# Moving the three-way bf16 split of the edge attributes from GpSimd to VectorE in the first layer, with a new schedule for splits and masks

A Trainium2 kernel in raw Bass, reviewed for correctness before it was run.

## The reference

~~~python
import numpy as np
import jax
import jax.numpy as jnp
def _softmax(x, axis=-1):
    return jax.nn.softmax(x, axis=axis)
def _gelu(x):
    return jax.nn.gelu(x, approximate=True)
def _silu(x):
    return jax.nn.silu(x)
def _sigmoid(x):
    return jax.nn.sigmoid(x)
def _layernorm(x, axis=-1, eps=1e-05):
    m = jnp.mean(x, axis=axis, keepdims=True)
    v = jnp.var(x, axis=axis, keepdims=True)
    return (x - m) / jnp.sqrt(v + eps)
def _scatter_add(tgt, idx, src, axis=0):
    return tgt.at[idx].add(src)
def _segment_sum(src, seg, n):
    return jax.ops.segment_sum(src, seg, n)
kernel_name = 'mk_gnn_resnorm_d1_gnn_r8_a9337d'
def setup_inputs(seed: int=0):
    np.random.seed(seed)
    _w = jnp.asarray
    def _rec_inputs():
        import jax
        import jax.numpy as jnp
        _gk = jax.random.key(seed)
        x = -0.000202 + 1 * jax.random.normal(jax.random.fold_in(_gk, 1), (12500, 64), jnp.float32)
        _s = jax.random.randint(jax.random.fold_in(_gk, 2), (100000,), 0, 12500, jnp.int32)
        _d = jax.random.randint(jax.random.fold_in(_gk, 3), (100000,), 0, 12500, jnp.int32)
        _loop = jnp.arange(12500, dtype=jnp.int32)
        src = jnp.concatenate([_s, _d, _loop])
        dst = jnp.concatenate([_d, _s, _loop])
        _o = jnp.argsort(dst, stable=True)
        src = src[_o]
        dst = dst[_o]
        edge_attr_16 = -5.3897e-05 + 0.999841 * jax.random.normal(jax.random.fold_in(_gk, 11), (212500, 16), jnp.float32)
        return (x, src, dst, edge_attr_16)
    x, src, dst, edge_attr_16 = _rec_inputs()
    def _L0_gnn_setup():
        import jax, jax.numpy as jnp
        import numpy as np
        N, E, D, ED, H, O = (12500, 200000, 64, 16, 64, 64)
        key = jax.random.key(seed)
        ks = jax.random.split(key, 8)
        fan_in = 2 * D + ED
        s = 1.0 / np.sqrt(fan_in)
        return {'x': jax.random.normal(ks[0], (N, D), dtype=jnp.float32), 'edge_attr': jax.random.normal(ks[1], (E, ED), dtype=jnp.float32), 'edge_index': jax.random.randint(ks[2], (2, E), 0, N, dtype=jnp.int32), 'W1': jax.random.normal(ks[3], (fan_in, H), dtype=jnp.float32) * s, 'b1': jnp.zeros((H,), dtype=jnp.float32), 'W2': jax.random.normal(ks[4], (2 * H + ED, H), dtype=jnp.float32) * s, 'b2': jnp.zeros((H,), dtype=jnp.float32), 'W3': jax.random.normal(ks[5], (2 * H + ED, O), dtype=jnp.float32) * s, 'b3': jnp.zeros((O,), dtype=jnp.float32)}
    _L0_gnn_all = _L0_gnn_setup()
    _L0_gnn_in = {k: v for k, v in _L0_gnn_all.items() if k in ('W1', 'b1', 'W2', 'b2', 'W3', 'b3')}
    del _L0_gnn_all
    return {'x': x, 'src': src, 'dst': dst, 'edge_attr_16': edge_attr_16, 'L0_gnn_W1': _L0_gnn_in['W1'], 'L0_gnn_b1': _L0_gnn_in['b1'], 'L0_gnn_W2': _L0_gnn_in['W2'], 'L0_gnn_b2': _L0_gnn_in['b2'], 'L0_gnn_W3': _L0_gnn_in['W3'], 'L0_gnn_b3': _L0_gnn_in['b3']}
def reference(x, src, dst, edge_attr_16, L0_gnn_W1, L0_gnn_b1, L0_gnn_W2, L0_gnn_b2, L0_gnn_W3, L0_gnn_b3):
    import jax
    import jax.numpy as jnp
    def _L0_gnn_ref(x, edge_attr, edge_index, W1, b1, W2, b2, W3, b3):
        import jax, jax.numpy as jnp
        import numpy as np
        N, E, D, ED, H, O = (12500, 200000, 64, 16, 64, 64)
        src = edge_index[0]
        dst = edge_index[1]
        n_nodes = x.shape[0]
        def conv(h, W, b):
            m = jnp.concatenate([h[dst], h[src], edge_attr], axis=1) @ W + b
            return jax.ops.segment_sum(m, dst, num_segments=n_nodes)
        h = jax.nn.relu(conv(x, W1, b1))
        h = jax.nn.relu(conv(h, W2, b2))
        return conv(h, W3, b3)
    edge_index = jnp.stack([src, dst])
    x = _layernorm(x + _L0_gnn_ref(x, edge_attr_16, edge_index, L0_gnn_W1, L0_gnn_b1, L0_gnn_W2, L0_gnn_b2, L0_gnn_W3, L0_gnn_b3), axis=-1)
    return x
_drawn_inputs = setup_inputs
def setup_inputs(seed=0):
    import zlib
    import numpy as np
    out = dict(_drawn_inputs(seed))
    spreads = {'L0_gnn_b1': (0.0, 0.1), 'L0_gnn_b2': (0.0, 0.577), 'L0_gnn_b3': (0.0, 0.8)}
    factors = {}
    for name, (base, spread) in spreads.items():
        noise = np.random.default_rng([zlib.crc32(name.encode()), seed]).standard_normal(out[name].shape)
        drawn = base * np.exp(spread * noise) if base else spread * noise
        out[name] = jnp.asarray(drawn.astype(out[name].dtype))
    for name, factor in factors.items():
        out[name] = (out[name] * factor).astype(out[name].dtype)
    return out
~~~

## The kernel before

This version passed the check below.

Parts that the change does not touch are left out, as marked.

~~~python
import concourse.bass as bass
from concourse import mybir
from contextlib import ExitStack
def gnn_kernel(nc, x, src, dst, edge_attr, weights, out):
    fp32 = mybir.dt.float32
    bf16 = mybir.dt.bfloat16
    fp16 = mybir.dt.float16
    fp8 = mybir.dt.float8e4
    i32 = mybir.dt.int32
    u8 = mybir.dt.uint8
    ALU = mybir.AluOpType
    ACT = mybir.ActivationFunctionType
    X = mybir.AxisListType.X
    N, D = x.shape
    E, ED = edge_attr.shape
    P = nc.NUM_PARTITIONS
    LAYERS = len(weights)
    L = 125
    TILES = N // L
    T = 4
    B = T * L
    BATCHES = TILES // T
    W = 5
    CHUNKS = B // W
    ALL_CHUNKS = N // W
    KEYS = TILES * W
    COLS = KEYS + W
    assert TILES * L == N and CHUNKS == TILES and BATCHES * T == TILES
    FAR = 125
    DENSE = B - FAR
    NEAR = 5
    GW = DENSE // NEAR
    BUILDS = DENSE // W
    PIECES = 5
    SPAN = BATCHES // PIECES
    RUN = L // SPAN
    PIECE = BUILDS // RUN
    LISTS = PIECES * PIECE
    assert PIECES * SPAN == BATCHES and RUN * SPAN == L and PIECE * RUN == BUILDS
    COLUMNS = (TILES + 1) * DENSE
    BLOCK = -(-COLUMNS // 4) * 4
    PIECE_AT = [0, 16, 24, 32, 40]
    WORDS = TILES * DENSE // 2
    PAUSES = [0, 6, 12]
    QUARTERS = [0, 24, 50, 74, TILES]
    J = 11
    FJ = 18
    ROWS = [0, 112, L]
    PER_BATCH = NEAR + 1
    GROUPS = BATCHES * PER_BATCH
    GROUP_CHUNKS = GW // W
    GROUP = P * J
    FAR_GROUP = P * FJ
    STEPS = E // P
    TABLE = -(-(STEPS + 1) // 4) * 4
    TABLE_Q = TABLE // 4
    BANK = 512
    assert TABLE_Q <= BANK and COLS <= BANK and E % P and NEAR * GROUP_CHUNKS * W == DENSE
    PARTS = 3
    EXACT = 87.0
    ROUND = 12582912.0
    EPS = 1e-5
    DMA = 16
    LOWS = 5
    KEY_RING = 7
    RING = 4
    BUILD = 5
    AROWS = 3 * ED + 1
    OWN = D + AROWS
    UNIT = 10
    UNITS = TILES // UNIT
    SUM_AFTER = [1, 3, 4, 6, 8, 9]
    FIRST_MASK_AT = 5
    MASK_AT = [BUILDS * u // UNITS + 3 for u in SUM_AFTER[0:NEAR]]
    FAR_MASK_AT = [18, 42, 57]
    NODES_AT = [63, 66, 68, 70, 72]
    GATHERS = [FJ * k // NEAR for k in range(NEAR + 1)]
    FAR_PIECE = FJ // len(FAR_MASK_AT)
    assert FAR_PIECE * len(FAR_MASK_AT) == FJ
    assert BUILDS % LOWS == 0 and len(SUM_AFTER) == PER_BATCH and NODES_AT[-1] < BUILDS
    S = D + ED + 1
    rows_d = [nc.dram_tensor(f"rows_{n}", (BATCHES, L, T, D), fp32).ap() for n in range(1, LAYERS)]
    feats = [x] + [nc.dram_tensor(f"feats_{n}", (N, D), fp32).ap() for n in range(1, LAYERS)]
    counts = nc.dram_tensor("counts", (BATCHES, L, WORDS), bf16).ap()
    parts_d = [nc.dram_tensor(f"parts_{n}", (N, PARTS * D), bf16).ap() for n in range(LAYERS)]
    attr_sums = nc.dram_tensor("attr_sums", (BATCHES, AROWS, B), fp32).ap()
    starts_d = nc.dram_tensor("starts", (L * LISTS,), fp32).ap()
    far_starts_d = nc.dram_tensor("far_starts", (BATCHES,), fp32).ap()
    slow_acc = nc.dram_tensor("slow_acc", (N, S), fp32).ap()
    ctx = ExitStack()
    with ctx:
        def sb(name, shape, dt=fp32):
            return ctx.enter_context(nc.sbuf_tensor(name, shape, dt))
        def sem(name):
            return ctx.enter_context(nc.semaphore(name))
        parts_flat = sb("parts", [P, 2 * TILES * PARTS * D], bf16)
        parts = parts_flat[:, :].rearrange("p (k t a d) -> p k t a d", k=2, t=TILES, a=PARTS)
        blocks_flat = sb("blocks", [P, 2 * BLOCK], fp8)
        blocks = blocks_flat[:, :].rearrange("p (k c) -> p k c", k=2)[:, :, 0:COLUMNS].rearrange("p k (t s) -> p k t s", s=DENSE)
        block_words = blocks_flat[:, :].bitcast(bf16).rearrange("p (k c) -> p k c", k=2)
        block_codes = blocks_flat[:, :].bitcast(u8).rearrange("p (k c) -> p k c", k=2)[:, :, TILES * DENSE:COLUMNS]
        SLOT = T * PARTS * D
        second = parts_flat[:, TILES * PARTS * D:2 * TILES * PARTS * D]
        slots = second.bitcast(fp32).rearrange("p (b c) -> p b c", b=BATCHES)
        keys = slots[:, :, 0:BUILDS]
        lows = second.rearrange("p (b c) -> p b c", b=BATCHES)[:, :, 2 * BUILDS:3 * BUILDS]
        x_stage = slots[0:L, :, SLOT // 2 - T * D:SLOT // 2].rearrange("p b (t d) -> p b t d", d=D)
        assert 3 * BUILDS <= SLOT - 2 * T * D
        from_one = sb("from_one", [P, KEYS], fp16)
        ident = sb("ident", [P, P])
# ... lines 111 to 113 left out
        masks = sb("masks", [P, 2, J, GW], bf16)
        attr_stage = sb("attr_stage", [P, RING, FJ * ED])
        attr_parts = sb("attr_parts", [P, 2, FJ, AROWS + 1], bf16)
        dst_stage = sb("dst_stage", [P, RING, J], i32)
        group_start = sb("group_start", [1, GROUPS], i32)
        far_rows = sb("far_rows", [P, 2, FJ, PARTS * D], bf16)
        far_masks = sb("far_masks", [P, 2, FJ, FAR], fp8)
        far_src = sb("far_src", [P, BATCHES, FJ], i32)
        far_dst = sb("far_dst", [P, BATCHES, FJ], i32)
        w_src = [sb(f"w_src{n}", [2 * D, D]) for n in range(LAYERS)]
        w_own = [sb(f"w_own{n}", [OWN, D]) for n in range(LAYERS)]
# ... lines 125 to 170 left out
        ps = ctx.enter_context(nc.psum_tensor("ps", [P, 8, BANK], fp32))
# ... lines 172 to 247 left out
        ALL = LAYERS * BATCHES
        LAST = (LAYERS - 1) * BATCHES
        def slow_buf(at, width, dt=fp32, rows=P):
            return blocks_flat[0:rows, at * 4:(at + width) * 4].bitcast(dt)
        ZERO = TILES * S
# ... lines 253 to 261 left out
        AT = ZERO + 3 * S + 2 * P + 3
# ... lines 263 to 277 left out
        TURNS = STEPS + 1
        LEFT_OVER = E - STEPS * P
# ... lines 280 to 300 left out
        slow_tile_seen = sem("slow_tile_seen")
        def slow_turns(engine, layer, turn):
            turn(0, layer * TURNS, P)
            with engine.Fori(1, STEPS) as i:
                turn(i, i + layer * TURNS, P)
            turn(STEPS, layer * TURNS + STEPS, LEFT_OVER)
        def slow_sp(sp):
            sp.wait_ge(slow_cleared, 1)
            for layer, (w, b) in enumerate(weights):
                if layer:
                    sp.wait_ge(slow_stored, (layer * TILES + 1) * DMA)
                sp.dma_start(slow_w[0:D + ED, :], w[D:2 * D + ED, :]).then_inc(slow_w_loaded, DMA)
                sp.dma_start(slow_w[D + ED:S, :], b.rearrange("(a d) -> a d", a=1)).then_inc(slow_w_loaded, DMA)
                sp.dma_start(slow_acc.rearrange("(p t) c -> p (t c)", p=L), slow_zero).then_inc(slow_zeroed, DMA)
                def turn(i, n, count):
                    if not isinstance(i, int) or i:
                        sp.wait_ge(slow_scattered[layer], i * DMA)
# ... lines 318 to 335 left out
            sp.wait_ge(slow_stored, (LAYERS * TILES + 1) * DMA)
        def slow_pool(pool):
            for layer in range(LAYERS):
                pool.wait_ge(slow_zeroed, (layer + 1) * DMA)
                def turn(i, n, count):
                    for loaded in slow_loaded[layer]:
                        pool.wait_ge(loaded, (i + 1) * DMA)
                    pool.sem_inc(slow_seen, 1)
                    nc.gpsimd.indirect_dma_start(
                        slow_rows[0:count, 0:D], None, feats[layer],
                        bass.IndirectOffsetOnAxis(ap=slow_src[0:count, 0:1], axis=0)).then_inc(slow_gathered[layer], DMA)
                    nc.gpsimd.indirect_dma_start(
                        slow_old[0:count, :], None, slow_acc,
                        bass.IndirectOffsetOnAxis(ap=slow_dst[0:count, 0:1], axis=0)).then_inc(slow_gathered[layer], DMA)
                    pool.wait_ge(slow_new_ready, n + 1)
                    pool.sem_inc(slow_seen, 1)
                    nc.gpsimd.indirect_dma_start(
# ... lines 353 to 360 left out
        def slow_dve(dve):
# ... lines 362 to 364 left out
            for layer in range(LAYERS):
                def turn(i, n, count):
                    dve.wait_ge(slow_loaded[layer][1], (i + 1) * DMA)
                    nc.vector.tensor_copy(slow_dst_f[0:count, :], slow_dst[0:count, :])
# ... lines 369 to 404 left out
        def slow_pe(pe):
            for layer in range(LAYERS):
                def turn(i, n, count):
                    pe.wait_ge(slow_dst_ready, n + 1)
                    nc.tensor.matmul(slow_turn_ps[:, 0:count], slow_wide[0:count, :], ident[0:count, 0:count],
# ... lines 410 to 472 left out
        def start_of(engine, n):
            size = GROUP if n % PER_BATCH < NEAR else FAR_GROUP
            return engine.value_load(group_start[0:1, n:n + 1], min_val=0, max_val=E - size)
        def landed_of(n):
            return sum(2 if m % PER_BATCH < NEAR else 1 for m in range(n % RING, n + 1, RING)) * DMA
        def masked_of(n):
# ... lines 479 to 485 left out
        def _(sp):
# ... lines 487 to 494 left out
            for n, (w, b) in enumerate(weights):
# ... lines 496 to 499 left out
                for part in range(PARTS):
                    sp.dma_start(w_own[n][D + part * ED:D + (part + 1) * ED, :], w[2 * D:2 * D + ED, :]).then_inc(w_loaded, DMA)
            def load_block(g, q):
                b = g % BATCHES
# ... lines 504 to 536 left out
            def load_group(n):
                s = n % RING
                if n >= RING:
                    sp.wait_ge(attr_split, (n - RING + 1) * PARTS)
                    sp.wait_ge(masked, masked_of(n - RING))
                start = start_of(sp, n)
                b, k = divmod(n, PER_BATCH)
                size, js = (GROUP, J) if k < NEAR else (FAR_GROUP, FJ)
                sp.dma_start(attr_stage[:, s, 0:js * ED], edge_attr[bass.ds(start, size), :].rearrange("(p j) c -> p (j c)", j=js)
                             ).then_inc(attr_landed[s], DMA)
                if k < NEAR:
                    sp.dma_start(dst_stage[:, s, :], dst[bass.ds(start, size)].rearrange("(p j) -> p j", j=js)
                                 ).then_inc(attr_landed[s], DMA)
            def load_far(b):
                start = start_of(sp, b * PER_BATCH + NEAR)
# ... lines 552 to 586 left out
            with sp.If(worse > 0):
                slow_sp(sp)
        @block.gpsimd
        def _(pool):
            nc.gpsimd.iota(first_node[:, 0:LISTS].rearrange("p (i l) -> p i l", l=PIECE), pattern=[[SPAN * B, PIECES], [RUN * W, PIECE]],
                           base=0, channel_multiplier=W, allow_small_or_imprecise_dtypes=True).then_inc(consts_ready, 1)
            nc.gpsimd.iota(first_node[0:BATCHES, LISTS:LISTS + 1], pattern=[[0, 1]], base=DENSE, channel_multiplier=B,
                           allow_small_or_imprecise_dtypes=True).then_inc(consts_ready, 1)
            nc.gpsimd.iota(run_of, pattern=[[0, 1]], base=0, channel_multiplier=1,
                           allow_small_or_imprecise_dtypes=True).then_inc(consts_ready, 1)
            nc.gpsimd.iota(from_one[:, :], pattern=[[1, KEYS]], base=1, channel_multiplier=0,
                           allow_small_or_imprecise_dtypes=True).then_inc(consts_ready, 1)
            nc.gpsimd.memset(ident[:, :], 0.0).then_inc(consts_ready, 1)
            pool.wait_ge(consts_ready, 5)
            nc.gpsimd.affine_select(out=ident[:, :], in_=ident[:, :], compare_op=ALU.not_equal, fill=1.0,
                                    base=0, pattern=[[-1, P]], channel_multiplier=1).then_inc(consts_ready, 1)
            def one_by_one(edges):
                return edges.rearrange("(e a) -> e a", a=1)
            def gather_window(edges, into, k, rows, landed):
                nc.gpsimd.indirect_dma_start(
                    into[0:rows, k, :], None, one_by_one(edges),
                    bass.IndirectOffsetOnAxis(ap=base_ints[0:rows, k:k + 1], axis=0)).then_inc(landed, DMA)
            for i in range(PIECES):
                pool.wait_ge(bases_ready, i + 1)
                for k in range(i * PIECE, (i + 1) * PIECE):
                    gather_window(dst, dst_w, k, L, dst_landed[i])
                for k in range(i * PIECE, (i + 1) * PIECE):
                    gather_window(src, src_w, k, L, src_landed[i])
            gather_window(dst, dst_w, LISTS, BATCHES, far_window_landed)
            def gather_rows(g, j):
                layer = g // BATCHES
                if j == 0:
                    if layer == 0:
                        pool.wait_ge(far_src_loaded[g % 2], (g // 2 + 1) * DMA)
                    if g % BATCHES <= 1:
                        pool.wait_ge(parts_stored[layer], (2 * BATCHES if layer else 2) * DMA)
                    if g >= 2:
                        pool.wait_ge(far_summed, g - 1)
                nc.gpsimd.indirect_dma_start(
                    far_rows[:, g % 2, j, :], None, parts_d[layer],
                    bass.IndirectOffsetOnAxis(ap=far_src[:, g % BATCHES, j:j + 1], axis=0)).then_inc(far_landed[g % 2], DMA)
            rests = [0]
            def rest():
                nc.gpsimd.tensor_scalar(attr_stage[:, 3, 0:256], attr_stage[:, 1, 0:256], 1.0, None, ALU.mult
                                        ).then_inc(rested, 1)
                rests[0] += 1
                pool.wait_ge(rested, rests[0])
            def gather_batch(g):
                for j in range(FJ):
                    if j in PAUSES:
                        rest()
                    gather_rows(g, j)
            def split_attr(n):
                s, turn = n % RING, n % 2
                pool.wait_ge(attr_landed[s], landed_of(n))
                if n >= 2:
                    pool.wait_ge(attr_summed, n - 1)
                js = J if n % PER_BATCH < NEAR else FJ
                values = attr_stage[:, s, 0:js * ED].rearrange("p (j c) -> p j c", c=ED)
                into = [attr_parts[:, turn, 0:js, part * ED:(part + 1) * ED] for part in range(PARTS)]
                nc.gpsimd.tensor_copy(into[0], values).then_inc(attr_split, 1)
                pool.wait_ge(attr_split, n * PARTS + 1)
                nc.gpsimd.tensor_tensor(values, values, into[0], ALU.subtract).then_inc(attr_left, 1)
                pool.wait_ge(attr_left, n + 1)
                nc.gpsimd.tensor_copy(into[1], values).then_inc(attr_split, 1)
                pool.wait_ge(attr_split, n * PARTS + 2)
                nc.gpsimd.tensor_tensor(into[2], values, into[1], ALU.subtract).then_inc(attr_split, 1)
            for g in range(BATCHES):
                for k in range(PER_BATCH):
                    split_attr(g * PER_BATCH + k)
                    if k < NEAR:
                        for j in range(GATHERS[k], GATHERS[k + 1]):
                            gather_rows(g, j)
            for g in range(BATCHES, ALL):
                if g % BATCHES == 0:
                    gather_batch(g)
                if (g + 1) % BATCHES:
                    gather_batch(g + 1)
            pool.wait_ge(bad_ready, 1)
            worse = pool.value_load(bad[0:1, 0:1], min_val=0, max_val=1)
            with pool.If(worse > 0):
                slow_pool(pool)
        @block.scalar
        def _(act):
            act.wait_ge(table_spread, 1)
            nc.scalar.copy(table_rows.rearrange("p (q c) -> p q c", q=4), table_ps).then_inc(table_kept, 1)
            def x_part(part):
                return parts[0:L, 0, :, part, :].rearrange("p (b t) d -> p b t d", t=T)
            def keep_keys(i):
                for which, into in enumerate((keys, lows)):
                    act.wait_ge(keys_turned, 2 * i + which + 1)
                    nc.scalar.copy(into[:, i * SPAN:(i + 1) * SPAN, :].rearrange("p b (l r) -> p l b r", r=RUN),
                                   ps[:, 6 + which, 0:PIECE * L].rearrange("p (l b r) -> p l b r", l=PIECE, b=SPAN)
                                   ).then_inc(keys_kept, 1)
            keep_keys(0)
            act.wait_ge(x_staged, T * DMA)
            nc.scalar.copy(x_part(0), x_stage).then_inc(x_hi, 1)
            def keep_counts(b, n):
                c = b * BUILDS + n
                if n == 0 and b == 1:
                    act.wait_ge(starts_stored, 2 * DMA)
                if n == 0 and b >= 2:
                    act.wait_ge(counts_stored[b % 2], b // 2 * 2 * DMA)
                    act.wait_ge(applied, b - 1)
                    act.wait_ge(often_seen, b - 1)
                act.wait_ge(built, c + 1)
# ... lines 693 to 695 left out
            def store_counts(b):
                act.wait_ge(kept, (b + 1) * BUILDS)
                for r in range(2):
                    rows = slice(ROWS[r], ROWS[r + 1])
# ... lines 700 to 716 left out
            for g in range(-1, BATCHES):
                for n in range(BUILDS):
                    if g == -1:
                        if n == 4:
                            act.wait_ge(x_left, 1)
                            nc.scalar.copy(x_part(1), x_stage).then_inc(x_mid, 1)
                        elif n and n in PIECE_AT:
                            keep_keys(PIECE_AT.index(n))
                    if g >= 1 and n == 20:
# ... lines 726 to 763 left out
        def _(dve):
# ... lines 765 to 825 left out
            def give_starts():
# ... lines 827 to 829 left out
                ordered(nc.vector.scalar_tensor_tensor(out=starts[:, 0:LISTS], in0=coarse[:, 0:LISTS], scalar=float(2 * P),
                                                       in1=rest_of[:, 0:LISTS], op0=ALU.add, op1=ALU.subtract))
                nc.vector.scalar_tensor_tensor(out=starts[0:BATCHES, lists], in0=coarse[0:BATCHES, lists], scalar=float(2 * P),
                                               in1=rest_of[0:BATCHES, lists], op0=ALU.add, op1=ALU.subtract
                                               ).then_inc(starts_ready, 1)
            def place_groups():
                dve.wait_ge(start_row_loaded, PER_BATCH * DMA)
                ordered(nc.vector.tensor_tensor(group_len, start_row[:, 1:GROUPS + 1], start_row[:, 0:GROUPS], ALU.subtract))
                far_len = group_len.rearrange("a (b k) -> a b k", k=PER_BATCH)[:, :, NEAR:PER_BATCH]
                far_start = start_row[:, 0:GROUPS].rearrange("a (b k) -> a b k", k=PER_BATCH)[:, :, NEAR:PER_BATCH]
                ordered(nc.vector.tensor_scalar(far_len, far_len, float(GROUP - FAR_GROUP), None, ALU.add))
                ordered(nc.vector.tensor_reduce(flags[:, 2:3], group_len, axis=X, op=ALU.max))
                ordered(nc.vector.tensor_scalar(far_start, far_start, float(E - FAR_GROUP), None, ALU.min))
                nc.vector.tensor_scalar(group_start[:, :], start_row[:, 0:GROUPS], float(E - GROUP), None, ALU.min
                                        ).then_inc(group_start_ready, 1)
                nc.vector.tensor_scalar(flags[:, 2:3], flags[:, 2:3], float(GROUP) + 0.5, None, ALU.is_ge)
            def x_part(part):
                return parts[0:L, 0, :, part, :].rearrange("p (b t) d -> p b t d", t=T)
            def set_up(n):
                if n == 0:
                    piece_bases(3)
                elif n == 1:
                    dve.wait_ge(x_hi, 1)
                    nc.vector.tensor_tensor(x_stage, x_stage, x_part(0), ALU.subtract).then_inc(x_left, 1)
                elif n == 4:
                    find_bases([LISTS], BATCHES)
                    ordered(nc.vector.engine_nop())
                    piece_bases(4)
                elif n == 10:
                    dve.wait_ge(x_mid, 1)
                    nc.vector.tensor_tensor(x_part(2), x_stage, x_part(1), ALU.subtract).then_inc(x_split, 1)
                elif n in PIECE_AT:
                    sort_out(PIECE_AT.index(n))
                elif n == PIECE_AT[-1] + 1:
                    give_starts()
                elif n == 60:
                    place_groups()
            for i in range(3):
                piece_bases(i)
            sort_out(0)
            def make_low(b, n):
                m = (b * BUILDS + n) // LOWS
                if n == 0 and b % SPAN == 0:
                    dve.wait_ge(keys_kept, 2 * (b // SPAN + 1))
                if m >= 2:
                    dve.wait_ge(built, (m - 1) * LOWS)
                nc.vector.tensor_tensor(
                    is_low[:, m % 2, :, :],
                    from_one[:, 0:L].rearrange("p (a l) -> p a l", a=1).to_broadcast([P, LOWS, L]),
                    lows[:, b, n:n + LOWS].rearrange("p (c a) -> p c a", a=1).to_broadcast([P, LOWS, L]),
                    ALU.is_equal)
            def make_key(b, n):
                c = b * BUILDS + n
                if c >= KEY_RING:
                    dve.wait_ge(built, c - KEY_RING + 1)
                nc.vector.tensor_scalar(is_key[:, c % KEY_RING, 0:KEYS], from_one[:, :], keys[:, b, n:n + 1],
                                        None, ALU.is_equal).then_inc(keyed, 1)
            def make_mask(b, k):
                n = b * PER_BATCH + k
                if n >= 2:
                    dve.wait_ge(attr_summed, n - 1)
                dve.wait_ge(attr_landed[n % RING], landed_of(n))
                nc.vector.scalar_tensor_tensor(
                    out=masks[:, n % 2, :, :],
                    in0=dst_stage[:, n % RING, :].rearrange("p (j a) -> p j a", a=1).to_broadcast([P, J, GW]),
                    scalar=float(b * B + k * GW - 1),
                    in1=from_one[:, 0:GW].rearrange("p (a n) -> p a n", a=1).to_broadcast([P, J, GW]),
                    op0=ALU.subtract, op1=ALU.is_equal).then_inc(masked, 1)
            def make_far_masks(g, js=slice(0, FJ)):
                b = g % BATCHES
                if js.start == 0:
                    if g < BATCHES:
                        dve.wait_ge(far_dst_loaded[g % 2], (g // 2 + 1) * DMA)
                    if g >= 2:
                        dve.wait_ge(far_summed, g - 1)
                shape = [P, js.stop - js.start, FAR]
                nc.vector.scalar_tensor_tensor(
                    out=far_masks[:, g % 2, js, :],
                    in0=far_dst[:, b, js].rearrange("p (j a) -> p j a", a=1).to_broadcast(shape),
                    scalar=float(b * B + DENSE - 1),
                    in1=from_one[:, 0:FAR].rearrange("p (a n) -> p a n", a=1).to_broadcast(shape),
                    op0=ALU.subtract, op1=ALU.is_equal, saturate=False).then_inc(far_masked, 1)
            def keep_acc(g):
                dve.wait_ge(far_summed, g + 1)
                if g:
                    dve.wait_ge(conv_ready, g)
                nc.vector.tensor_copy(acc_sb, acc_ps(g, slice(0, B))).then_inc(acc_kept, 1)
            def keep_attr(b):
                dve.wait_ge(attr_summed, (b + 1) * PER_BATCH)
                if b >= 2:
                    dve.wait_ge(attr_stored[b % 2], b // 2 * DMA)
# ... lines 921 to 927 left out
            def look(b):
                dve.wait_ge(kept, (b + 1) * BUILDS)
                nc.vector.tensor_reduce(often[:, b:b + 1], block_codes[0:L, b % 2, :], axis=X, op=ALU.max
                                        ).then_inc(often_seen, 1)
            def high_of(b):
                return [parts[0:L, 1, b * T:(b + 1) * T, k, :] for k in range(PARTS)]
            def step(ins):
                ins.then_inc(dve_step, 1)
# ... lines 936 to 945 left out
            def node_rests(g):
                dve.wait_ge(dve_step, steps[0])
                step(nc.vector.scalar_tensor_tensor(out=left[:, :, :], in0=z[:, :, :], scalar=0.0, in1=high_of(g)[0],
                                                    op0=ALU.max, op1=ALU.subtract))
            def node_mids(g):
                dve.wait_ge(dve_step, steps[0])
                step(nc.vector.tensor_copy(high_of(g)[1], left[:, :, :]))
            def node_lows(g):
                dve.wait_ge(dve_step, steps[0])
                nc.vector.tensor_tensor(high_of(g)[2], left[:, :, :], high_of(g)[1], ALU.subtract).then_inc(parts_ready, 1)
            def make_nodes(g):
                layer, b = divmod(g, BATCHES)
                dve.wait_ge(conv_ready, g + 1)
                if g:
                    dve.wait_ge(*((parts_ready, g) if g <= LAST else (nodes_ready, g)))
                if 1 <= g <= LAST:
                    dve.wait_ge(nodes_ready, g)
                nc.vector.tensor_copy(z[:, :, :], z_ps).then_inc(conv_taken, 1)
                dve.wait_ge(conv_taken, g + 1)
                if layer < LAYERS - 1:
                    to = [parts[0:L, (layer + 1) % 2, b * T:(b + 1) * T, k, :] for k in range(PARTS)]
                    ordered(nc.vector.tensor_scalar(to[0], z[:, :, :], 0.0, None, ALU.max))
                    ordered(nc.vector.scalar_tensor_tensor(out=left[:, :, :], in0=z[:, :, :], scalar=0.0, in1=to[0],
                                                           op0=ALU.max, op1=ALU.subtract))
                    ordered(nc.vector.tensor_copy(to[1], left[:, :, :]))
                    nc.vector.tensor_tensor(to[2], left[:, :, :], to[1], ALU.subtract).then_inc(parts_ready, 1)
                    return
                n = g - LAST
                dve.wait_ge(x_loaded[g % 2], (n // 2 + 1) * 2 * DMA)
                ordered(nc.vector.tensor_tensor(z[:, :, :], z[:, :, :], x_rows[:, g % 2, :, :], ALU.add))
                ordered(nc.vector.tensor_reduce(mean[:, :], z[:, :, :], axis=X, op=ALU.add))
                ordered(nc.vector.scalar_tensor_tensor(out=z[:, :, :], in0=per_node(mean[:, :]), scalar=-1.0 / D,
                                                       in1=z[:, :, :], op0=ALU.mult, op1=ALU.add))
                ordered(nc.vector.tensor_tensor(left[:, :, :], z[:, :, :], z[:, :, :], ALU.mult))
                nc.vector.tensor_reduce(var[:, :], left[:, :, :], axis=X, op=ALU.add).then_inc(var_ready, 1)
                dve.wait_ge(std_ready, n + 1)
                ordered(nc.vector.reciprocal(rstd[:, :], std[:, :]))
                dve.wait_ge(nodes_stored[g % 2], g // 2 * 2 * DMA)
                nc.vector.tensor_tensor(node_rows[:, g % 2, :, :], z[:, :, :], per_node(rstd[:, :]), ALU.mult
                                        ).then_inc(nodes_ready, 1)
            def find_bad():
                ordered(nc.vector.tensor_reduce(flag_rows[:, 1:2], deg[:, :], axis=X, op=ALU.add))
                nc.vector.tensor_reduce(flag_rows[:, 3:4], deg[:, :].rearrange("p (b t) -> p b t", t=T)[:, :, T - 1], axis=X, op=ALU.add)
                ordered(nc.vector.tensor_reduce(flag_rows[:, 4:5], found_of[:, :], axis=X, op=ALU.add))
                ordered(nc.vector.tensor_tensor(flag_rows[:, 5:6], flag_rows[:, 1:2], flag_rows[:, 3:4], ALU.subtract))
                nc.vector.tensor_tensor(flag_rows[:, 2:3], flag_rows[:, 5:6], flag_rows[:, 4:5], ALU.subtract)
                nc.vector.tensor_reduce(flag_rows[:, 0:1], often[:, :], axis=X, op=ALU.max).then_inc(flags_ready, 1)
                dve.wait_ge(flags_turned, 1)
                nc.vector.tensor_reduce(flags[:, 0:1], flag_ps[:, 0:L], axis=X, op=ALU.max)
                nc.vector.tensor_scalar(flags[:, 1:2], flag_ps[:, L:L + 1], float(E) - 0.5, None, ALU.is_lt)
                ordered(nc.vector.tensor_scalar(flags[:, 3:4], flag_ps[:, L + 1:L + 2], 0.5, None, ALU.is_ge))
                ordered(nc.vector.tensor_scalar(flags[:, 0:1], flags[:, 0:1], EXACT + 0.5, None, ALU.is_ge))
                ordered(nc.vector.tensor_reduce(flags[:, 4:5], flags[:, 0:4], axis=X, op=ALU.max))
                nc.vector.tensor_copy(bad[:, :], flags[:, 4:5]).then_inc(bad_ready, 1)
            for g in range(-1, BATCHES):
                for n in range(BUILDS):
                    if g == -1:
                        set_up(n)
                    if g + 1 < BATCHES:
                        if n % LOWS == 0:
                            make_low(g + 1, n)
                        make_key(g + 1, n)
                    if g >= 0:
                        if n == FIRST_MASK_AT:
                            make_mask(g, 0)
                            look(g)
                        elif n in MASK_AT[1:NEAR]:
                            make_mask(g, MASK_AT.index(n))
                        elif n in FAR_MASK_AT:
                            piece = FAR_MASK_AT.index(n)
                            make_far_masks(g, slice(piece * FAR_PIECE, (piece + 1) * FAR_PIECE))
                    if g >= 1:
                        if n == FIRST_MASK_AT:
                            keep_acc(g - 1)
                        elif n == 7:
                            keep_attr(g - 1)
                        elif n == 12:
                            keep_deg(g - 1)
                        elif n == 32:
                            keep_h(g - 1)
                        elif n == NODES_AT[0]:
                            take_nodes(g - 1)
                        elif n == NODES_AT[1]:
                            node_highs(g - 1)
                        elif n == NODES_AT[2]:
                            node_rests(g - 1)
                        elif n == NODES_AT[3]:
                            node_mids(g - 1)
                        elif n == NODES_AT[4]:
                            node_lows(g - 1)
            keep_attr(BATCHES - 1)
            keep_acc(BATCHES - 1)
            keep_deg(BATCHES - 1)
            keep_h(BATCHES - 1)
            make_far_masks(BATCHES)
            make_nodes(BATCHES - 1)
            find_bad()
# ... lines 1043 to 1052 left out
        def _(pe):
# ... lines 1054 to 1069 left out
            turn_keys(0)
            pe.wait_ge(w_loaded, (4 + PARTS) * LAYERS * DMA)
            def build_chunk(b, n):
                c = b * BUILDS + n
# ... lines 1074 to 1080 left out
            def apply_wide(g, t):
                layer, b = divmod(g, BATCHES)
                if t == 0:
                    if layer == 0:
                        pe.wait_ge(kept, (b + 1) * BUILDS)
                        if b == 0:
                            pe.wait_ge(x_split, 1)
# ... lines 1088 to 1090 left out
                    if g >= 1:
                        pe.wait_ge(acc_kept, g if g <= BATCHES else g - 1)
                if layer and b == 0 and t == TILES - T:
                    pe.wait_ge(parts_ready, g)
                if layer and t in QUARTERS:
                    pe.wait_ge(block_loaded[g % 2][QUARTERS.index(t)], loads_of(g) * 2 * DMA)
                nc.tensor.matmul(acc_ps(g), parts[0:L, layer % 2, t, 0:2, :].rearrange("p k d -> p (k d)"),
                                 blocks[0:L, g % 2, t, :], start=(t == 0), stop=False)
# ... lines 1099 to 1105 left out
            def sum_attr(b, k):
                group = b * PER_BATCH + k
                if k < NEAR:
                    pe.wait_ge(masked, b * NEAR + k + 1)
                else:
                    pe.wait_ge(far_masked, far_masked_of(b))
                pe.wait_ge(attr_split, (group + 1) * PARTS)
                if k == 0 and b:
                    pe.wait_ge(attr_kept, b)
# ... lines 1115 to 1118 left out
                for j in range(js):
                    last = nc.tensor.matmul(attr_ps[:, at], attr_parts[:, group % 2, j, 0:AROWS], mask[:, j, :],
                                            start=(j == 0), stop=(j == js - 1))
                last.then_inc(attr_summed, 1)
            def sum_far(g):
                at = slice(DENSE, B)
                pe.wait_ge(far_masked, far_masked_of(g))
                pe.wait_ge(far_landed[g % 2], (g // 2 + 1) * FJ * DMA)
                for j in range(FJ):
                    nc.tensor.matmul(acc_ps(g, at), far_rows[:, g % 2, j, 0:2 * D], far_masks[:, g % 2, j, :],
# ... lines 1129 to 1243 left out
_INS = ["x", "src", "dst", "edge_attr_16", "L0_gnn_W1", "L0_gnn_b1", "L0_gnn_W2", "L0_gnn_b2",
        "L0_gnn_W3", "L0_gnn_b3"]
def kernel(**inputs):
# ... lines 1247 to 1252 left out
    for name in _INS:
        a = _np.ascontiguousarray(inputs[name])
        arrays[f"in_{name}"] = a
        aps[name] = nc.dram_tensor(f"in_{name}", a.shape, _mybir.dt.from_np(a.dtype), kind="ExternalInput").ap()
    out = nc.dram_tensor("out_0", inputs["x"].shape, _mybir.dt.float32, kind="ExternalOutput").ap()
# ... lines 1258 to 1262 left out
~~~

## The change

In the first layer, GpSimd both issued the far-row gathers and split each staged group of fp32 edge attributes into three bf16 parts. The change hands the split to VectorE as four small steps per group, spread over consecutive build slots by `SPLIT_AT`. `MASK_AT` and `FAR_MASK_AT` are retimed to fit between them. GpSimd then only issues gathers, and waits once for all splits before its later `rest()` calls reuse `attr_stage`.

~~~diff
--- before.py
+++ after.py
@@ -70,12 +70,12 @@
     UNIT = 10
     UNITS = TILES // UNIT
     SUM_AFTER = [1, 3, 4, 6, 8, 9]
     FIRST_MASK_AT = 5
-    MASK_AT = [BUILDS * u // UNITS + 3 for u in SUM_AFTER[0:NEAR]]
-    FAR_MASK_AT = [18, 42, 57]
+    MASK_AT = [FIRST_MASK_AT, 19, 28, 42, 54]
+    FAR_MASK_AT = [9, 30, 51]
+    SPLIT_AT = [1, 13, 22, 36, 45, 58]
     NODES_AT = [63, 66, 68, 70, 72]
-    GATHERS = [FJ * k // NEAR for k in range(NEAR + 1)]
     FAR_PIECE = FJ // len(FAR_MASK_AT)
     assert FAR_PIECE * len(FAR_MASK_AT) == FJ
     assert BUILDS % LOWS == 0 and len(SUM_AFTER) == PER_BATCH and NODES_AT[-1] < BUILDS
     S = D + ED + 1
@@ -635,29 +635,12 @@
                 for j in range(FJ):
                     if j in PAUSES:
                         rest()
                     gather_rows(g, j)
-            def split_attr(n):
-                s, turn = n % RING, n % 2
-                pool.wait_ge(attr_landed[s], landed_of(n))
-                if n >= 2:
-                    pool.wait_ge(attr_summed, n - 1)
-                js = J if n % PER_BATCH < NEAR else FJ
-                values = attr_stage[:, s, 0:js * ED].rearrange("p (j c) -> p j c", c=ED)
-                into = [attr_parts[:, turn, 0:js, part * ED:(part + 1) * ED] for part in range(PARTS)]
-                nc.gpsimd.tensor_copy(into[0], values).then_inc(attr_split, 1)
-                pool.wait_ge(attr_split, n * PARTS + 1)
-                nc.gpsimd.tensor_tensor(values, values, into[0], ALU.subtract).then_inc(attr_left, 1)
-                pool.wait_ge(attr_left, n + 1)
-                nc.gpsimd.tensor_copy(into[1], values).then_inc(attr_split, 1)
-                pool.wait_ge(attr_split, n * PARTS + 2)
-                nc.gpsimd.tensor_tensor(into[2], values, into[1], ALU.subtract).then_inc(attr_split, 1)
             for g in range(BATCHES):
-                for k in range(PER_BATCH):
-                    split_attr(g * PER_BATCH + k)
-                    if k < NEAR:
-                        for j in range(GATHERS[k], GATHERS[k + 1]):
-                            gather_rows(g, j)
+                for j in range(FJ):
+                    gather_rows(g, j)
+            pool.wait_ge(attr_split, GROUPS * PARTS)
             for g in range(BATCHES, ALL):
                 if g % BATCHES == 0:
                     gather_batch(g)
                 if (g + 1) % BATCHES:
@@ -883,8 +866,29 @@
                 if c >= KEY_RING:
                     dve.wait_ge(built, c - KEY_RING + 1)
                 nc.vector.tensor_scalar(is_key[:, c % KEY_RING, 0:KEYS], from_one[:, :], keys[:, b, n:n + 1],
                                         None, ALU.is_equal).then_inc(keyed, 1)
+            def split_high(n):
+                s = n % RING
+                dve.wait_ge(attr_landed[s], landed_of(n))
+                if n >= 2:
+                    dve.wait_ge(attr_summed, n - 1)
+                nc.vector.tensor_copy(attr_part(n, 0), attr_values(n)).then_inc(attr_split, 1)
+            def split_left(n):
+                dve.wait_ge(attr_split, n * PARTS + 1)
+                nc.vector.tensor_tensor(attr_values(n), attr_values(n), attr_part(n, 0), ALU.subtract).then_inc(attr_left, 1)
+            def split_mid(n):
+                dve.wait_ge(attr_left, n + 1)
+                nc.vector.tensor_copy(attr_part(n, 1), attr_values(n)).then_inc(attr_split, 1)
+            def split_low(n):
+                dve.wait_ge(attr_split, n * PARTS + 2)
+                nc.vector.tensor_tensor(attr_part(n, 2), attr_values(n), attr_part(n, 1), ALU.subtract).then_inc(attr_split, 1)
+            def attr_values(n):
+                js = J if n % PER_BATCH < NEAR else FJ
+                return attr_stage[:, n % RING, 0:js * ED].rearrange("p (j c) -> p j c", c=ED)
+            def attr_part(n, part):
+                js = J if n % PER_BATCH < NEAR else FJ
+                return attr_parts[:, n % 2, 0:js, part * ED:(part + 1) * ED]
             def make_mask(b, k):
                 n = b * PER_BATCH + k
                 if n >= 2:
                     dve.wait_ge(attr_summed, n - 1)
@@ -1005,8 +1009,16 @@
                         if n % LOWS == 0:
                             make_low(g + 1, n)
                         make_key(g + 1, n)
                     if g >= 0:
+                        if n in SPLIT_AT:
+                            split_high(g * PER_BATCH + SPLIT_AT.index(n))
+                        elif n - 1 in SPLIT_AT:
+                            split_left(g * PER_BATCH + SPLIT_AT.index(n - 1))
+                        elif n - 2 in SPLIT_AT:
+                            split_mid(g * PER_BATCH + SPLIT_AT.index(n - 2))
+                        elif n - 3 in SPLIT_AT:
+                            split_low(g * PER_BATCH + SPLIT_AT.index(n - 3))
                         if n == FIRST_MASK_AT:
                             make_mask(g, 0)
                             look(g)
                         elif n in MASK_AT[1:NEAR]:
~~~

## The check

The check is the build for the chip, then a run in the instruction-level simulator with its race detector on. The run must end, and the outputs must be finite and agree with the reference within bounds. The ways it can end:

A. it passes
B. a data race: two accesses to the same memory (SBUF, PSUM or DRAM) that nothing orders, a PSUM bank conflict among them
C. a semaphore race: a wait that different increments can meet, or an increment or clear that is not ordered with a wait and can change what the wait sees
D. deadlock or hang: instructions wait on each other for ever, whether the build finds the cycle, the simulator stops, or the run times out
E. NaN or inf turns up in an output or on the way
F. wrong values: finite, but they differ from the reference by more than the check allows
G. a read of memory that was never written or still holds another tile's data, or an access out of bounds
H. the build refuses the kernel: no space, an operand or instruction that the hardware rules do not allow, or a check of the builder such as low-precision accumulation
I. the chip stops the program with an error

## The review, before the run

**Split chain on VectorE.** The four steps of group n run at slots s, s+1, s+2 and s+3, with s in [1, 13, 22, 36, 45, 58]. Runs end at 4, 16, 25, 39, 48 and 61, so no two groups overlap and the if/elif ladder drops none.
- Program order alone does not make a same-engine read-after-write safe (the Trainium skill, "VectorE: DVE Perf Modes").
- Each dependent step waits: `attr_split >= n * PARTS + 1`, `attr_left >= n + 1`, `attr_split >= n * PARTS + 2`.
- One engine now makes 3 × 150 = 450 increments, which equals the new GpSimd wait `GROUPS * PARTS`.

**attr_stage.** SP writes it, and VectorE reads it and subtracts in place after `attr_landed[s] >= landed_of(n)`. SP reloads a slot only after `attr_split >= (n - RING + 1) * PARTS` and `masked`. Both VectorE waits on that landing semaphore therefore precede its next increments. `rest()` touches slots 1 and 3 only after all 450 increments. Safe.

**attr_parts and masks.** `split_high` waits `attr_summed >= n - 1`, which frees the half read by group n-2. PE waits `(group + 1) * PARTS`. Mask order and counts are unchanged. Safe.

**far_masks.** The first piece moves from slot 18 to slot 9. `keep_acc(g-1)` at 5 and `keep_attr(g-1)` at 7 have already seen the sums of earlier batches. The explicit `far_summed` wait remains. Safe.

**Deadlock between VectorE and PE.** The key ring lets VectorE run at most to slot built + 6. If PE sums group k after unit `SUM_AFTER[k]`, it has built at most 15, 30, 37, 52, 67 and 75.
- The splits and masks PE needs are issued by slots 5, 19, 28, 42, 54 and 61, all within reach.
- In reverse, the splits at 22, 36, 45 and 58 need groups 0 to 3 summed, at 15, 30, 37 and 52 builds. Those keys are already issued.
- The splits at 1 and 13 need groups 4 and 5 of the previous batch. No cycle.

**Deadlock through SP.** Loads of groups 6g+4 and 6g+5 unblock after slots 5 and 19 and are needed at 45 and 58. `load_far(b)` must already precede `load_group(6b+5)`, because the old far mask at 18 came before mask 1 at 25. The new slot 9 still follows split 0 and mask 0. VectorE now blocks at 58 on a landing that only GpSimd awaited before. An SP wait on a late node step (slots 63 to 72) placed ahead of that load would now hang. The SP loop is not shown, but such an order would be odd.

**far_src_loaded, the least trusted place.** Two semaphores alternate by batch, and only GpSimd waits on them. With two DMAs in flight on one semaphore, a wait for the first one's count can pass before the first has landed (the Trainium skill, "DMA: Bandwidth & Descriptors"). Formerly GpSimd's own `attr_split` increments carried its wait back to SP.
- The path is now gather, `far_landed`, `sum_far(g)`, `far_summed`, `keep_acc(g)` at slot 5 of batch g+1, then split 1 of batch g+1 at slots 13 to 16, then SP.
- SP observes that at `load_group(6(g+1)+5)`. If `load_far(g+2)` follows all loads of batch g+1, as a plain per-batch loop gives, it is ordered.
- If it is prefetched inside batch g+1, before that load, this path does not order it. The data cannot collide, since `far_src` has a column block per batch.

**Gathers without breaks.** All 18 now go out in a row. `far_rows` reuse is still held by `far_summed >= g - 1`. `rest()` waits only for its own operation and never drained the DMA queue, so two batches outstanding is not new.

**Operands and numerics.** The mixed fp32/bf16 subtract matches the existing `x_stage` split. Operands are in SBUF and start at partition 0. Arithmetic and shapes are unchanged. The helpers are closures called after their definition. `GATHERS` has no other visible use.

Chances: A 0.66, B 0.04, C 0.13, D 0.10, E 0.01, F 0.02, G 0.01, H 0.02, I 0.01.

Forecast: A

## The result

The version passed the check. It also gave the right result on a Trainium2 chip.

## An earlier try

An earlier version of this change failed with a data race:

~~~text
RaceCondition: Single-core race (core 0)
READ(attr_stage) without proper synchronization with prior op WRITE(attr_stage) that updates attr_landed1 to 976, but this READ only waited on attr_landed1 >= 960. The prior op is SDMA packets on HWDGE queue of SP (qSPDynamicHW) engines 0,1,2,3,4,5,6,7,8,9,10,11,12,13,14,15 (#514 on engine 0).
Prior Instruction I-3359 :  SP DMACopy out=[dt.float32@attr_stage_set+288:[[1152, 128], [1, 176]], R64[SP_bcreg0_lo:SP_bcreg0_hi]] in=[dt.float32@in_edge_attr_16_set:R[SP_tmp_3357][[176, 128], [1, 176]], R64[SP_bcreg0_lo:SP_bcreg0_hi]] queue=qSPDynamicHW mode=Copy oob_is_err=True cce_op=AluOpType.bypass single_packet=False ant_dge_precooked=True  update:S[attr_landed1]+=16
Current Instruction I-5971 :  PL TensorScalarPtr out=[dt.float32@attr_stage_set+864:[[1152, 128], [1, 256]]] in=[dt.float32@attr_stage_set+288:[[1152, 128], [1, 256]], 1] op0=AluOpType.mult reverse0=False op1=AluOpType.bypass reverse1=False apply_transpose=False is_tensor_scalar_addr=False is_scalar_tensor_tensor=False is_tensor_tensor_scan=False negate_second_output=False  update:S[rested]++1
~~~

From that version to this one:

~~~diff
--- before.py
+++ after.py
@@ -633,18 +633,19 @@
                 pool.wait_ge(rested, rests[0])
             def gather_batch(g):
                 for j in range(FJ):
                     if j in PAUSES:
                         rest()
                     gather_rows(g, j)
             for g in range(BATCHES):
                 for j in range(FJ):
                     gather_rows(g, j)
+            pool.wait_ge(attr_split, GROUPS * PARTS)
             for g in range(BATCHES, ALL):
                 if g % BATCHES == 0:
                     gather_batch(g)
                 if (g + 1) % BATCHES:
                     gather_batch(g + 1)
             pool.wait_ge(bad_ready, 1)
             worse = pool.value_load(bad[0:1, 0:1], min_val=0, max_val=1)
             with pool.If(worse > 0):
                 slow_pool(pool)
~~~

## Why

**GpSimd's `rest()` on `attr_stage`: the place that decided it.** `rest()` reads slot 1 and writes slot 3 of `attr_stage`. Before the change, GpSimd ran `split_attr` itself, so it had waited on every landing before its first `rest()`. Moving the split to VectorE took that order away.

The earlier try had the same kernel without `pool.wait_ge(attr_split, GROUPS * PARTS)`, and the detector reported the race on slot 1.
- Its message says the read "only waited on attr_landed1 >= 960", while the write "updates attr_landed1 to 976".
- Slot 1 holds groups 1, 5, 9 and so on. Their DMA counts repeat 2, 1, 2, so groups 1 to 141 give 60 DMAs, which is 960.
- The value 976 is the first DMA of group 145, which is k = 1 of batch 24, the last batch. Its width of 176 matches `J * ED` = 11 × 16.

The added line repairs this. VectorE makes three `attr_split` increments per group, and 150 groups give 450, which equals `GROUPS * PARTS`. No other count can meet that wait. Each group's first increment follows `dve.wait_ge(attr_landed[s], landed_of(n))`, so the chain is landing, VectorE, GpSimd. It also orders `rest()`'s write to slot 3 after VectorE's last access there.

A small slip would undo it. A wait for `(GROUPS - 1) * PARTS` = 447 would leave out group 149, which lies in slot 1 (149 % 4 = 1), the slot that `rest()` reads (not run).

**The new wait cannot close a cycle in the code shown.** In GpSimd's code it stands after the loop that issues all layer-0 gathers for batches 0 to 24. VectorE's last splits stand in batch 24 at slots 58 to 61. They need sums of layer 0, and those need no gather placed after the wait. Putting the wait ahead of the gathers could hang, because `keep_acc` on VectorE waits on `far_summed` (not run).

**The split chain on VectorE.** Each step after the first reads what the step before wrote, and each of these three has its own wait: `n * PARTS + 1`, `n + 1`, `n * PARTS + 2`. The entries of `SPLIT_AT` are at least 9 apart, so the four-way `elif` ladder never meets two groups at one slot. With two entries one to three slots apart, one branch would hide another and a step would be dropped; the counts would then fall short (not run).

**Reuse of `attr_parts` and `attr_stage`.** `dve.wait_ge(attr_summed, n - 1)` holds the overwrite of a half until group n-2 has been summed. SP's reload still waits on `attr_split` at `(n - RING + 1) * PARTS`, and VectorE now makes that count in the same group order.

**Schedule.** The new mask slots keep the order of masks and groups. If PE sums group k after unit `SUM_AFTER[k]`, every split and mask it needs is issued before VectorE's key ring can stop it. The run ended, so no deadlock arose.

**Not settled.** PE's main loop and SP's load order are among the lines left out. That `far_src_loaded` stays ordered rests on the pass, not on lines that can be read here. No run shows whether the change is faster.

## On a chip

This version was run on a Trainium2 chip and gave the right result, so correctness there is shown for that run. Speed stays open: the Trainium skill, "SBUF — State Buffer", says that a VectorE instruction with two SBUF inputs contends with a GpSimd instruction that reads SBUF, and two of the four split steps have two SBUF inputs. No timing is shown.

## The review in hindsight

The forecast was right. The deciding step was "`rest()` touches slots 1 and 3 only after all 450 increments. Safe.", together with the count 3 × 150 = 450. The earlier try confirms it: without that wait, the access raced.

The emphasis could have been better, though that step was right. The review named `far_src_loaded` as the least trusted place and gave a semaphore race 0.13, against 0.04 for a data race. It dealt with `rest()` on `attr_stage` in a sentence and did not say that the new wait was the only line there to order GpSimd after the last landings. The code showed this: `split_attr` had held GpSimd's only visible waits on `attr_landed`, while `rest()` stayed behind with its accesses to slots 1 and 3. In the code shown, the layer-0 gathers that remain wait on `far_src_loaded`, `parts_stored` and `far_summed`, and the last `far_summed` wait, at g = 24, is for 23.

The two deadlock sections were sound. They worked out slots with numbers, marked the assumption about PE with "If" and said that the SP loop is not shown.

## What to carry to other kernels

When work moves from one engine to another, the old engine loses every wait that went with it. List what else that engine still does with the same buffer, scratch uses and delays included, and find for each the line that now orders it. Where one wait stands in for many, work out the full count, and check that nothing needed to reach it comes after the wait in the waiting engine's own code.
